# A change to a kernel

A Trainium2 kernel in Tile. Each change is traced through the code before it is run; then its result is given, and at the end why.

## The inputs

From the reference program:

~~~python
kernel_name = 'mk_adj_resnorm_d2_adj_512_b29884'
def setup_inputs(seed: int = 0):
    np.random.seed(seed)
    _w = jnp.asarray
    def _rec_inputs():
        import jax
        import jax.numpy as jnp
        _gk = jax.random.key(seed)
        x = -0.0005207 + 1.001 * jax.random.normal(jax.random.fold_in(_gk, 1), (4096, 512), jnp.float32)
        _a = jax.random.bernoulli(jax.random.fold_in(_gk, 2), 0.0078125, (4096, 4096))
        _af = _a.astype(jnp.float32)
        adj = _af
        return x, adj
    x, adj = _rec_inputs()
    def _L0_gnn_setup():
        import jax, jax.numpy as jnp
        import numpy as np
        N = 4096
        IN = 512
        D = 128
        H = 4
        SLOPE = 0.2
        NEG = -1e+30
        key = jax.random.key(seed)
        ks = jax.random.split(key, 8)
        stdv = 1.0 / np.sqrt(H * D)
        inputs = jax.random.normal(ks[0], (N, IN), jnp.float32)
        adjacency = jax.random.randint(ks[1], (N, N), 0, 2).astype(jnp.float32)
        weight = jax.random.uniform(ks[2], (IN, H * D), jnp.float32, -stdv, stdv)
        weight_u = jax.random.uniform(ks[3], (H, D, 1), jnp.float32, -1.0, 1.0)
        weight_v = jax.random.uniform(ks[4], (H, D, 1), jnp.float32, -1.0, 1.0)
        bias = jax.random.uniform(ks[5], (1, H * D), jnp.float32, -stdv, stdv)
        proj_w = jax.random.normal(ks[6], (IN, H * D), jnp.float32) * 0.02
        proj_b = jnp.zeros((H * D,), jnp.float32)
        return {'inputs': inputs, 'adjacency': adjacency, 'weight': weight, 'weight_u': weight_u, 'weight_v': weight_v, 'bias': bias, 'proj_w': proj_w, 'proj_b': proj_b}
    _L0_gnn_all = _L0_gnn_setup()
    _L0_gnn_in = {k: v for k, v in _L0_gnn_all.items() if k in ('weight', 'weight_u', 'weight_v', 'bias', 'proj_w', 'proj_b', )}
    del _L0_gnn_all
    def _L1_gnn_setup():
        import jax, jax.numpy as jnp
        import numpy as np
        N = 4096
        INPUT_DIM = 512
        KEY_DIM = 64
        OUT_DIM = 512
        N_HEADS = 8
        IDENTITY_BIAS = 0.01
        MASK_VAL = 1e+16
        def _xavier(key, shape, gain=np.sqrt(2.0)):
            std = gain * np.sqrt(2.0 / (shape[-2] + shape[-1]))
            return jax.random.normal(key, shape, dtype=jnp.float32) * np.float32(std)
        key = jax.random.key(seed)
        kx, ka, kk, kq, kv, ko = jax.random.split(key, 6)
        node_matrix = jax.random.normal(kx, (N, INPUT_DIM), dtype=jnp.float32)
        adjacency_matrix = jax.random.bernoulli(ka, 0.01, (N, N)).astype(jnp.float32)
        Wks = _xavier(kk, (N_HEADS, INPUT_DIM, KEY_DIM))
        Wqs = _xavier(kq, (N_HEADS, INPUT_DIM, KEY_DIM))
        Wvs = _xavier(kv, (N_HEADS, INPUT_DIM, KEY_DIM))
        Wo = _xavier(ko, (N_HEADS, KEY_DIM, OUT_DIM))
        return {'node_matrix': node_matrix, 'adjacency_matrix': adjacency_matrix, 'Wks': Wks, 'Wqs': Wqs, 'Wvs': Wvs, 'Wo': Wo}
    _L1_gnn_all = _L1_gnn_setup()
    _L1_gnn_in = {k: v for k, v in _L1_gnn_all.items() if k in ('Wks', 'Wqs', 'Wvs', 'Wo', )}
    del _L1_gnn_all
    return {
        "x": x,
        "adj": adj,
        "L0_gnn_weight": _L0_gnn_in["weight"],
        "L0_gnn_weight_u": _L0_gnn_in["weight_u"],
        "L0_gnn_weight_v": _L0_gnn_in["weight_v"],
        "L0_gnn_bias": _L0_gnn_in["bias"],
        "L0_gnn_proj_w": _L0_gnn_in["proj_w"],
        "L0_gnn_proj_b": _L0_gnn_in["proj_b"],
        "L1_gnn_Wks": _L1_gnn_in["Wks"],
        "L1_gnn_Wqs": _L1_gnn_in["Wqs"],
        "L1_gnn_Wvs": _L1_gnn_in["Wvs"],
        "L1_gnn_Wo": _L1_gnn_in["Wo"],
    }
~~~

## The kernel

This version passes the check below. Parts that the changes do not touch are left out, as marked.

~~~python
from contextlib import ExitStack
import concourse.bass as bass
import concourse.tile as tile
from concourse import mybir
from concourse.masks import make_identity
from concourse._compat import with_exitstack
F32 = mybir.dt.float32
BF16 = mybir.dt.bfloat16
I32 = mybir.dt.int32
F8 = mybir.dt.float8e4
AF = mybir.ActivationFunctionType
ALU = mybir.AluOpType
AX = mybir.AxisListType
DRAM = bass.MemoryType.DRAM
PSUM = bass.MemoryType.PSUM
P = 128
EPS = 1e-5
NEG = -1e30
SLOPE = 0.2
MASK_VAL = 1e16
IDENTITY_BIAS = 0.01
LOWEST = -3.0e38
F_MAX = 40.0
SUM_MIN = 1e-20
SUM_MAX = 1e30
class Later:
    def __init__(self):
        self.n = 0
        self.todo = []
    def at(self, steps, fn):
        self.todo.append((self.n + steps, fn))
    def step(self):
        self.n += 1
        due = [fn for n, fn in self.todo if n <= self.n]
        self.todo = [(n, fn) for n, fn in self.todo if n > self.n]
        for fn in due:
            fn()
    def flush(self):
        while self.todo:
            self.step()
# ... lines 41 to 57 left out
):
    nc = tc.nc
    N, D = x.shape
    H0, D0, _ = weight_u.shape
    H1, _, KD = wks.shape
    NT = N // P
    NG = NT // 4
    KC = D // P
    PW = 1024
    NP = N // PW
    BT = PW // P
    LA = 6
    HP = P // KD
    const = ctx.enter_context(tc.tile_pool(name="gconst", bufs=1))
    small = ctx.enter_context(tc.tile_pool(name="gsmall", bufs=3))
    dram = ctx.enter_context(tc.tile_pool(name="gdram", bufs=1, space=DRAM))
    ident = const.tile([P, P], F32, name="ident")
    make_identity(nc, ident)
    minus_half = const.tile([P, 1], F32, name="minus_half")
    nc.gpsimd.memset(minus_half, -0.5)
    base_d = [dram.tile([P, D], F32, name=f"base_d{i}") for i in range(NT)]
    x1_d = [dram.tile([P, D], F32, name=f"x1_d{i}") for i in range(NT)]
    q_d = [dram.tile([P, KC, 4, P], F32, name=f"q_d{g}") for g in range(NG)]
    def rows(src, g):
        return src[g * 4 * P:(g + 1) * 4 * P, :].rearrange("(t p) d -> p t d", p=P)
    def on_all_partitions(src, n):
        return bass.AP(tensor=src.tensor, offset=src.offset, ap=[[0, P], [1, n]])
    def layernorm(dst, y):
        st = small.tile([P, 6], F32, name="bn_st")
        nc.vector.bn_stats(st, y)
        mv = small.tile([P, 2], F32, name="bn_mv")
        nc.vector.bn_aggr(mv, st)
        ve = small.tile([P, 1], F32, name="bn_ve")
        nc.gpsimd.tensor_scalar(ve, mv[:, 1:2], EPS, None, op0=ALU.add)
        rs = small.tile([P, 1], F32, name="bn_rs")
        nc.gpsimd.tensor_tensor(rs, ve, minus_half, op=ALU.pow)
        nc.vector.tensor_scalar(dst, y, mv[:, 0:1], rs, op0=ALU.subtract, op1=ALU.mult)
    def transpose_group(dst, src, psum, tag):
        for c in range(KC):
            p = psum.tile([P, 4, P], F32, name=tag)
            for t in range(4):
                nc.tensor.transpose(p[:, t, :], src[:, t, c * P:(c + 1) * P], ident)
            if c % 2:
                nc.vector.tensor_copy(dst[:, c, :], p.rearrange("p t r -> p (t r)"))
            else:
                nc.scalar.activation(dst[:, c, :], p.rearrange("p t r -> p (t r)"), AF.Copy)
    def attention(heads, width, values, front, finish, ring, work, psum, copy_engine):
        pending = []
        state = {}
        def drain():
            if pending:
                pending.pop(0)()
        def products(i, h, c, k, pt):
            def go():
                o = state[i]["o"]
                for b in range(4):
                    j = c * BT + k * 4 + b
                    nc.tensor.matmul(o[:, h * width:(h + 1) * width], pt[:, b, :],
                                     values[:, j, h * width:(h + 1) * width],
                                     start=(j == 0), stop=(j == NT - 1))
                if h == heads - 1 and j == NT - 1:
                    s = state.pop(i)
                    finish(i, s["o"], s["nm"], s["sums"])
            return go
        def back(i, h, c):
            s = state[i]
            if h == 0 and c == 0:
                s["o"] = psum.tile([P, heads * width], F32, name="o_ps", bufs=1)
# ... lines 126 to 128 left out
            for k in range(BT // 4):
                p = psum.tile([P, 4, P], F32, name="t_ps", bufs=2)
# ... lines 131 to 133 left out
                pt = work.tile([P, 4, P], F32, name="pt", bufs=3)
# ... lines 135 to 141 left out
        for n in range(len(steps) + LA):
            if n < len(steps):
                i, h, c = steps[n]
                if h == 0 and c == 0:
                    state[i] = {
                        "nm": small.tile([P, heads], F32, name="nm"),
                        "sums": small.tile([P, heads, NP], F32, name="sums"),
                    }
                if c == 0:
                    mx = small.tile([P, NP], F32, name="mx")
                z = ring.tile([P, PW], F32, name="z")
# ... lines 153 to 161 left out
    def one_over_sums(sums, heads):
        total = small.tile([P, heads], F32, name="total")
        nc.vector.tensor_reduce(total, sums, AX.X, ALU.add)
        rinv = small.tile([P, heads], F32, name="rinv")
        nc.vector.reciprocal(rinv, total)
        return rinv
    with tc.tile_pool(name="l0", bufs=1) as l0:
        support = l0.tile([P, NT, D], F32, name="support")
        f1_b = l0.tile([P, H0, N], F32, name="f1_b")
        f2 = l0.tile([P, NT, H0], F32, name="f2")
        with tc.tile_pool(name="l0s", bufs=2) as sp, \
                tc.tile_pool(name="l0sp", bufs=2, space=PSUM) as ps:
            w_sb = sp.tile([P, KC, D], F32, name="w_sb", bufs=1)
            pw_sb = sp.tile([P, KC, D], F32, name="pw_sb", bufs=1)
            uv = sp.tile([P, 2, D], F32, name="uv", bufs=1)
            bb = sp.tile([P, 2, D], F32, name="bb", bufs=1)
            xs = {}
            def load_x(g):
                xs[g] = sp.tile([P, 4, D], F32, name="x_sb")
                nc.sync.dma_start(xs[g], rows(x, g))
# ... lines 182 to 189 left out
            for g in range(NG):
# ... lines 191 to 193 left out
                xT = sp.tile([P, KC, 4 * P], F32, name="xT")
                transpose_group(xT, xg, ps, "t_ps")
                f1 = sp.tile([P, 4, H0], F32, name="f1")
                for t in range(4):
                    i = 4 * g + t
                    s_ps = ps.tile([P, D], F32, name="s_ps")
# ... lines 200 to 202 left out
                    b_ps = ps.tile([P, D], F32, name="b_ps")
# ... lines 204 to 207 left out
                    for k, f in ((0, f1[:, t, :]), (1, f2[:, i, :])):
                        prod = sp.tile([P, H0, D0], F32, name="prod")
# ... lines 210 to 212 left out
                    base = sp.tile([P, D], F32, name="base")
# ... lines 214 to 216 left out
                for h in range(H0):
                    p = ps.tile([P, 4, P], F32, name="f_ps")
# ... lines 219 to 223 left out
        with tc.tile_pool(name="l0w", bufs=2) as wp, \
                tc.tile_pool(name="l0r", bufs=LA + 2) as ring, \
                tc.tile_pool(name="l0p", bufs=1, space=PSUM) as ps:
            adjs = {}
            bases = {}
            def load_adj(i, c):
                adjs[i, c] = wp.tile([P, PW], F32, name="adj_sb", bufs=NP + 1)
                nc.sync.dma_start(adjs[i, c], adj[i * P:(i + 1) * P, c * PW:(c + 1) * PW])
            def front0(i, h, c, z, m):
                if i == 0 and h == 0:
                    load_adj(0, c)
                if h == 1 and c == 0:
                    bases[i] = wp.tile([P, D], F32, name="y0")
# ... lines 237 to 242 left out
                pen = wp.tile([P, PW], F32, name="pen")
# ... lines 244 to 249 left out
            def finish0(i, o, nm, sums):
                rinv = one_over_sums(sums, H0)
                nc.vector.scalar_tensor_tensor(rinv, nm, -NEG, rinv, op0=ALU.not_equal,
                                               op1=ALU.mult)
                agg = wp.tile([P, H0, D0], F32, name="agg", bufs=1)
                nc.vector.tensor_mul(agg, o.rearrange("p (h d) -> p h d", h=H0),
                                     rinv[:, :, None].to_broadcast([P, H0, D0]))
                y = bases.pop(i)
                nc.vector.tensor_add(y, y, agg.rearrange("p h d -> p (h d)"))
                layernorm(y, y)
                nc.sync.dma_start(x1_d[i], y)
            attention(H0, D0, support, front0, finish0, ring, wp, ps, lambda k: "scalar")
    with tc.tile_pool(name="l1", bufs=1) as l1:
        kT = l1.tile([P, KC, N], F32, name="kT")
        v = l1.tile([P, NT, D], F32, name="v")
        wo_sb = l1.tile([P, KC, D], F32, name="wo_sb")
        nc.scalar.dma_start(wo_sb, wo.rearrange("(c a) k e -> (a k) c e", a=HP))
        with tc.tile_pool(name="l1s", bufs=2) as sp, \
                tc.tile_pool(name="l1sp", bufs=2, space=PSUM) as ps:
            w3 = {}
            for name, src in (("wk", wks), ("wv", wvs), ("wq", wqs)):
                w3[name] = sp.tile([P, KC, H1, KD], F32, name=name, bufs=1)
# ... lines 272 to 276 left out
            def load_x1(g):
                x1s[g] = sp.tile([P, 4, D], F32, name="x1_sb")
                for t in range(4):
                    nc.sync.dma_start(x1s[g][:, t, :], x1_d[4 * g + t])
            load_x1(0)
            for g in range(NG):
                if g + 1 < NG:
                    load_x1(g + 1)
                xT = sp.tile([P, KC, 4 * P], F32, name="x1T", bufs=1)
                transpose_group(xT, x1s.pop(g), ps, "t_ps")
                qg = sp.tile([P, KC, 4 * P], F32, name="q_sb", bufs=1)
                for m in range(KC):
                    k_ps = ps.tile([P, 4 * P], F32, name="k_ps")
# ... lines 290 to 293 left out
                    q_ps = ps.tile([P, 4 * P], F32, name="q_ps")
# ... lines 295 to 299 left out
                for t in range(4):
                    v_ps = ps.tile([P, D], F32, name="v_ps")
# ... lines 302 to 305 left out
        with tc.tile_pool(name="l1w", bufs=2) as wp, \
                tc.tile_pool(name="l1r", bufs=LA + 2) as ring, \
                tc.tile_pool(name="l1p", bufs=1, space=PSUM) as ps:
# ... lines 309 to 311 left out
            def load_q(i):
                qs[i] = wp.tile([P, KC, P], F32, name="qT")
                nc.sync.dma_start(qs[i], q_d[i // 4][:, :, i % 4, :])
            def load_pen(i, c):
                a = wp.tile([P, PW], F32, name="pen_sb", bufs=NP + 1)
                nc.sync.dma_start(a, adj[i * P:(i + 1) * P, c * PW:(c + 1) * PW])
                d = i * P - c * PW
                diag = 0 <= d < PW
                if diag:
                    nc.vector.tensor_tensor(a[:, d:d + P], a[:, d:d + P], ident, op=ALU.max)
                nc.gpsimd.tensor_scalar(a, a, -1.0, MASK_VAL, op0=ALU.add, op1=ALU.mult)
                if diag:
                    nc.vector.scalar_tensor_tensor(a[:, d:d + P], ident, IDENTITY_BIAS,
                                                   a[:, d:d + P], op0=ALU.mult, op1=ALU.add)
                pens[i, c] = a
            def front1(i, h, c, z, m):
# ... lines 328 to 331 left out
                if h == 1 and c == 0:
                    x1t[i] = wp.tile([P, D], F32, name="y1")
# ... lines 334 to 337 left out
                s_ps = ps.tile([P, PW], F32, name="s_ps", bufs=2)
# ... lines 339 to 348 left out
            def finish1(i, o, nm, sums):
                rinv = one_over_sums(sums, H1)
                o_sb = wp.tile([P, H1, KD], F32, name="o_sb", bufs=1)
# ... lines 352 to 354 left out
                t_ps = ps.tile([P, KC, P], F32, name="m_ps")
                for c in range(KC):
                    nc.tensor.transpose(t_ps[:, c, :], flat[:, c * P:(c + 1) * P], ident)
                oT = wp.tile([P, KC, P], F32, name="oT", bufs=1)
                nc.vector.tensor_copy(oT, t_ps)
                y_ps = ps.tile([P, D], F32, name="m_ps")
# ... lines 361 to 386 left out
):
    nc = tc.nc
    N, D = x.shape
    H0, D0, _ = weight_u.shape
    H1, _, KD = wks.shape
    NT = N // P
    G = 512
    NG = N // G
    GT = G // P
    KC = D // P
    HP = P // KD
    NP1 = H1 // HP
    CH = 8
    NCH = NT // CH
    W0 = D0 + 1
    W = 1024
    NW = N // W
    WT = W // P
    CJ = 4
    NCJ = NT // CJ
    BK = 3
    MS = 64
    MA = 32
    ctx.enter_context(tc.manual_schedule())
    main = ctx.enter_context(ExitStack())
    const = main.enter_context(tc.tile_pool(name="const", bufs=1))
    small = main.enter_context(tc.tile_pool(name="small", bufs=6))
    dram = main.enter_context(tc.tile_pool(name="dram", bufs=1, space=DRAM))
    ident = const.tile([P, P], F32, name="ident")
    make_identity(nc, ident)
    minus_half = const.tile([P, 1], F32, name="minus_half")
    nc.gpsimd.memset(minus_half, -0.5)
    ones = const.tile([P, KD], F32, name="ones")
    nc.gpsimd.memset(ones, 1.0)
    ident_e = const.tile([P, P], F32, name="ident_e")
    nc.vector.tensor_scalar(ident_e, ident, 1.0100501670841679, None, op0=ALU.mult)
    most = const.tile([P, NG * NP1], F32, name="most")
    total = const.tile([P, NG * NP1], F32, name="total")
    base_d = [dram.tile([P, D], F32, name=f"base_d{i}") for i in range(NT)]
    x1_d = [dram.tile([P, D], F32, name=f"x1_d{i}") for i in range(NT)]
    sup_d = [dram.tile([P, NT, W0], F32, name=f"sup_d{h}") for h in range(H0)]
    fr_d = [dram.tile([2, H0, W], F32, name=f"fr_d{w}") for w in range(NW)]
    adj_d = [[dram.tile([W, CJ * P], BF16, name=f"adj_d{w}_{c}") for c in range(NCJ)]
             for w in range(NW)]
    x1T_d = [dram.tile([P, KC, G], F32, name=f"x1T_d{g}") for g in range(NG)]
    k_d = [[dram.tile([P, 2, G], F32, name=f"k_d{m}_{c}") for c in range(NCH)]
           for m in range(NP1)]
    v_d = [[dram.tile([P, CH, P], F32, name=f"v_d{m}_{c}") for c in range(NCH)]
           for m in range(NP1)]
    q_d = [[dram.tile([P, G], F32, name=f"q_d{m}_{g}") for g in range(NG)]
           for m in range(NP1)]
    def on_all_partitions(src, n):
        return bass.AP(tensor=src.tensor, offset=src.offset, ap=[[0, P], [1, n]])
    def normal_factors(y):
        st = small.tile([P, 6], F32, name="bn_st")
        nc.vector.bn_stats(st, y)
        mv = small.tile([P, 2], F32, name="bn_mv")
        nc.vector.bn_aggr(mv, st)
        ve = small.tile([P, 1], F32, name="bn_ve")
        nc.gpsimd.tensor_scalar(ve, mv[:, 1:2], EPS, None, op0=ALU.add)
        rs = small.tile([P, 1], F32, name="bn_rs")
        nc.gpsimd.tensor_tensor(rs, ve, minus_half, op=ALU.pow)
        nb = small.tile([P, 1], F32, name="bn_nb")
# ... lines 450 to 452 left out
    def wait_by_tile(name, bufs, **kw):
        return tc.tile_pool(name=name, bufs=bufs, reuse_waits="tile", **kw)
    span = const.tile([P, NG, 4], F32, name="span")
    right = main.enter_context(ExitStack())
    xp = right.enter_context(tc.tile_pool(name="xp", bufs=2, space=PSUM, side="right"))
    later = Later()
    with tc.tile_pool(name="l0", bufs=NG) as l0, \
            tc.tile_pool(name="l0t", bufs=NCJ) as adjT_p, \
            tc.tile_pool(name="l0w", bufs=2) as wp, \
            tc.tile_pool(name="op", bufs=6, space=PSUM) as op:
        LA = 3
# ... lines 464 to 468 left out
        def narrow(w, c):
            if w:
                token = small.tile([P, 1], F32, name="token")
                nc.vector.memset(token, 0.0)
                seen = small.tile([P, 1], F32, name="seen")
                nc.gpsimd.tensor_copy(seen, token)
            nc.gpsimd.dma_start(adj_d[w][c],
                                adj[w * W:(w + 1) * W, c * CJ * P:(c + 1) * CJ * P])
        def turn_in0(w, c):
            stage[w, c] = adjT_p.tile([P, CJ, W], BF16, name="stage", bufs=2)
            nc.sync.dma_start_transpose(stage[w, c], adj_d[w][c])
        def shrink(w, c, k):
            if k == 0:
                adjT[w, c] = pools[w % 2][0].tile([P, CJ, W], F8, name="adjT", bufs=NCJ)
            nc.scalar.activation(adjT[w, c][:, k, :], stage[w, c][:, k, :], AF.Copy,
                                 saturate=False)
        def values(n, g):
            sup[n, g] = pools[n % 2][1].tile([P, GT, W0], F32, name="sup_t", bufs=NG)
            return sup[n, g]
        def load_fr(w, h):
            fr_t[w, h] = wp.tile([P, 2, W], F32, name="fr_t")
            src = fr_d[w]
            nc.sync.dma_start(
                fr_t[w, h],
                bass.AP(tensor=src.tensor, offset=src.offset + h * W,
                        ap=[[0, P], [H0 * W, 2], [1, W]]))
        def front(w, h, j):
            fr = fr_t[w, h]
            if j % 2 == 0:
                z = wp.tile([P, 2, W], F8, name="z")
# ... lines 499 to 502 left out
                az = wp.tile([P, 2, W], F8, name="az")
# ... lines 504 to 507 left out
            p = wp.tile([P, W], F32, name="p", bufs=LA + 1)
# ... lines 509 to 512 left out
        with tc.tile_pool(name="l0s", bufs=2) as sp:
            w_sb = [sp.tile([P, D], F32, name=f"w_sb{c}", bufs=1) for c in range(KC)]
            pw_sb = [sp.tile([P, D], F32, name=f"pw_sb{c}", bufs=1) for c in range(KC)]
            uv = sp.tile([P, 2, D], F32, name="uv", bufs=1)
            bb = sp.tile([P, 2, D], F32, name="bb", bufs=1)
            xs = {}
            def load_x(g):
                for t in range(GT):
                    i = g * GT + t
                    xs[i] = sp.tile([P, D], F32, name="x_sb", bufs=3 * GT)
                    nc.sync.dma_start(xs[i], x[i * P:(i + 1) * P, :])
# ... lines 524 to 533 left out
            def factors(g, s4):
                t0, t1 = g * GT, (g + 1) * GT
                a = sp.tile([P, GT, H0], F32, name="aj")
                nc.scalar.activation(a, fs[g][:, 0], AF.Exp)
                dj[g] = l0.tile([P, GT, H0], F32, name="dj")
                nc.scalar.activation(dj[g], fs[g][:, 0], AF.Exp, scale=SLOPE - 1.0)
                fr = sp.tile([P, 2, H0, GT], F32, name="fr")
# ... lines 541 to 555 left out
                def rest():
                    p = op.tile([P, G], F32, name="o_ps")[0:2 * H0 * GT, 0:P]
                    nc.tensor.transpose(p, fr.rearrange("p k h t -> p (k h t)"), ident)
                    row = sp.tile([2 * H0 * GT, P], F32, name="fr_row")
                    nc.vector.tensor_copy(row, p)
                    r0 = g * G % W
                    nc.sync.dma_start(
                        fr_d[g * G // W][:, :, r0:r0 + G].rearrange(
                            "k h (t r) -> (k h) t r", r=P), row)
# ... lines 565 to 572 left out
            beside.setdefault(NT - 2, []).append(lambda: [front(*u) for u in steps[0:LA]])
            xTs = {}
            def turn_x(g, c):
                if c == 0:
                    xTs[g] = sp.tile([P, KC, G], F32, name="xT")
                p = xp.tile([P, GT, P], F32, name="x_ps")
                for t in range(GT):
                    nc.tensor.transpose(p[:, t, :], xs[g * GT + t][:, c * P:(c + 1) * P], ident)
                dst = xTs[g][:, c, :]
                if c % 2:
                    nc.vector.tensor_copy(dst, p.rearrange("p t r -> p (t r)"))
                else:
                    nc.scalar.activation(dst, p.rearrange("p t r -> p (t r)"), AF.Copy)
            for c in range(KC):
                turn_x(0, c)
            for g in range(NG):
                xg = [xs[g * GT + t] for t in range(GT)]
                xT = xTs.pop(g)
                if g == 0:
                    nc.gpsimd.tensor_add(bb[:, 0, :], bb[:, 0, :], bb[:, 1, :])
                for t in range(GT):
                    nc.gpsimd.tensor_tensor(xg[t], xg[t], bb[:, 0, :], op=ALU.add)
                fs[g] = l0.tile([P, 2, GT, H0], F32, name="f")
                s4 = sp.tile([P, GT, H0, W0], F32, name="s4")
                for t in range(GT):
                    i = g * GT + t
                    if t == 1 and g + 2 < NG:
                        load_x(g + 2)
                    for fn in beside.get(i, []):
                        fn()
                    s_ps = op.tile([P, G], F32, name="o_ps")
                    for c in range(KC):
                        nc.tensor.matmul(s_ps, xT[:, c, t * P:(t + 1) * P], w_sb[c],
                                         start=(c == 0), stop=(c == KC - 1))
                    if g + 1 < NG:
                        turn_x(g + 1, t)
                    b_ps = op.tile([P, G], F32, name="o_ps")
                    for c in range(KC):
                        nc.tensor.matmul(b_ps, xT[:, c, t * P:(t + 1) * P], pw_sb[c],
                                         start=(c == 0), stop=(c == KC - 1))
                    nc.scalar.activation(s4[:, t, :, 0:D0],
                                         s_ps.rearrange("p (h d) -> p h d", h=H0), AF.Copy)
                    for k in range(2):
                        prod = sp.tile([P, H0, D0], F32, name="prod")
# ... lines 617 to 620 left out
                    base = sp.tile([P, D], F32, name="base", bufs=4)
                    nc.vector.tensor_tensor(base, b_ps, xg[t], op=ALU.add)
                    nc.sync.dma_start(base_d[i], base)
                    later.step()
                factors(g, s4)
            later.flush()
        turn_p = right.enter_context(wait_by_tile("turn", 2, side="right"))
        wk = turn_p.tile([P, KC, H1, KD], F32, name="wk", bufs=1)
        xTs = {}
        def load_w(dst, src, c):
            nc.sync.dma_start(dst[:, c], src[:, c * P:(c + 1) * P, :].rearrange("h p k -> p h k"))
        def load_xT(g):
            xTs[g] = turn_p.tile([P, KC, G], F32, name="xT1")
            nc.sync.dma_start(xTs[g], x1T_d[g])
        with wait_by_tile("l0v", 2) as vp:
            pools[1] = vp, vp
            def beside_unit(w, h, j):
                n = w * H0 + h
                if j == 2 * LA and n + 1 < len(passes):
                    w1, h1 = passes[n + 1]
                    load_fr(w1, h1)
                    for g in range(NG):
                        nc.sync.dma_start(values(n + 1, g), sup_d[h1][:, g * GT:(g + 1) * GT, :])
                u = h * NT + j
                if w + 1 < NW:
                    for c in range(NCJ):
                        if u == 20 + 10 * c:
# ... lines 648 to 650 left out
                        for k in range(CJ):
                            if u == 58 + 9 * c + 4 * k // 3:
                                shrink(w + 1, c, k)
                elif u % 4 == 0 and NT <= u < NT + 4 * KC:
                    load_w(wk, wks, (u - NT) // 4)
                elif h == H0 - 1 and j in (NT // 2, NT // 2 + CJ):
                    load_xT((j - NT // 2) // CJ)
            def finish(w, h, o):
                if h == 0:
                    agg_t[w] = turn_p.tile([P, WT, H0, D0], F32, name="agg", bufs=1)
                rinv = {}
                def invert(k):
                    width = min(BK, WT - k * BK)
                    den = small.tile([P, BK], F32, name="den")
                    nc.vector.tensor_scalar(den[:, 0:width], o[k][:, 0:width, D0], 1e-30, None,
                                            op0=ALU.max)
                    rinv[k] = small.tile([P, BK], F32, name="rinv")
                    nc.vector.reciprocal(rinv[k][:, 0:width], den[:, 0:width])
                def divide(t):
                    k, b = t // BK, t % BK
                    nc.scalar.activation(agg_t[w][:, t, h, :], o[k][:, b, 0:D0], AF.Copy,
                                         scale=rinv[k][:, b:b + 1])
                for k in range(len(o)):
                    later.at(2, lambda k=k: invert(k))
                for t in range(WT):
                    later.at(4 + t, lambda t=t: divide(t))
                    if h == H0 - 1:
                        later.at(5 + t, lambda t=t: add_base(w, t))
                        later.at(12 + 3 * t // 2, lambda t=t: close(w, t))
            def add_base(w, t):
                nc.gpsimd.dma_start(agg_t[w][:, t].rearrange("p h d -> p (h d)"),
                                    base_d[w * WT + t], accum_op=ALU.add)
            def close(w, t):
                i = w * WT + t
                y = agg_t[w][:, t].rearrange("p h d -> p (h d)")
                rs, nb = normal_factors(y)
                def normalise():
                    nc.scalar.activation(y, y, AF.Identity, bias=nb, scale=rs)
                    nc.sync.dma_start(x1_d[i], y)
                later.at(6, normalise)
                later.at(8 if w + 1 < NW else 11, lambda: turn(y, i))
            def turn(y, i):
                p = xp.tile([P, KC, P], F32, name="x_ps")
                for c in range(KC):
                    nc.tensor.transpose(p[:, c, :], y[:, c * P:(c + 1) * P], ident)
                later.at(2, lambda: turned(p, i))
            def turned(p, i):
                x1T = turn_p.tile([P, KC, P], F32, name="x1T", bufs=4)
                nc.scalar.activation(x1T, p, AF.Copy)
                nc.sync.dma_start(x1T_d[i // GT][:, :, i % GT * P:(i % GT + 1) * P], x1T)
            for n, (w, h, j) in enumerate(steps):
# ... lines 702 to 704 left out
                if j == 0:
                    o_t[w, h] = [op.tile([P, G], F32, name="o_ps")[:, 0:BK * W0].rearrange(
# ... lines 707 to 714 left out
                if j == NT - 1:
                    finish(w, h, o_t.pop((w, h)))
                later.step()
            for _ in range(4 + WT):
                later.step()
    with wait_by_tile("l1", 1) as l1, wait_by_tile("l1a", 2) as lp, \
            wait_by_tile("l1p", 3, space=PSUM) as ps:
        wo_sb = l1.tile([P, KC, D], F32, name="wo_sb")
        nc.scalar.dma_start(wo_sb, wo.rearrange("(c a) k e -> (a k) c e", a=HP))
        kt, vt, qt, at, mdt, pt, q_sum, o_t, o_sb, a_sum, on_t = ({} for _ in range(11))
        def turn_in(dst, g, j0):
            r = g * G % W
            nc.sync.dma_start_transpose(dst, adj_d[g * G // W][j0 // CJ][r:r + G, :])
        def load_adjT(g, c):
            at[g, c] = lp.tile([P, CH, G], BF16, name="adjT1", bufs=NCH + 2)
            for n in range(0, CH, CJ):
                turn_in(at[g, c][:, n:n + CJ, :], g, c * CH + n)
        def load_md(g):
            mdb = lp.tile([P, GT, G], BF16, name="mdb", bufs=1)
            turn_in(mdb, g, g * GT)
            mdt[g] = lp.tile([P, GT, G], F32, name="md")
            nc.gpsimd.dma_start(mdt[g], mdb)
        def finish_md(g):
            for t in range(GT):
                d = mdt[g][:, t, t * P:(t + 1) * P]
                nc.vector.tensor_tensor(d, d, ident_e, op=ALU.max)
        def load_kv(g, m, c):
            kt[g, m, c] = lp.tile([P, 2 * G], F32, name="k_sb", bufs=3)
            nc.sync.dma_start(kt[g, m, c], k_d[m][c].rearrange("p a r -> p (a r)"))
            vt[g, m, c] = lp.tile([P, CH, P], F32, name="v_sb", bufs=3)
            nc.sync.dma_start(vt[g, m, c], v_d[m][c])
        def load_q(g, m):
            qt[g, m] = lp.tile([P, G], F32, name="q_sb")
            nc.sync.dma_start(qt[g, m], q_d[m][g])
        with wait_by_tile("l1s", 2) as sp:
            wq = sp.tile([P, KC, H1, KD], F32, name="wq", bufs=1)
            wv = sp.tile([P, KC, H1, KD], F32, name="wv", bufs=1)
# ... lines 752 to 755 left out
            def keys_or_queries(g, w, dst):
                for m in range(0, NP1, 2):
                    s = ps.tile([P, HP, G], F32, name="s_ps")
                    for n in range(2):
                        for c in range(KC):
                            nc.tensor.matmul(s[:, n, :], w[:, c, (m + n) * P:(m + n + 1) * P],
                                             xTs[g][:, c, :], start=(c == 0), stop=(c == KC - 1))
                    kq = sp.tile([P, HP, G], F32, name="kq")
                    if w is wk:
                        nc.vector.tensor_copy(kq, s)
                    else:
                        nc.scalar.activation(kq, s, AF.Copy, scale=float(KD) ** -0.5)
                    for n in range(2):
                        nc.sync.dma_start(dst[m + n][g // 2][:, g % 2, :] if w is wk
                                          else dst[m + n][g], kq[:, n, :])
                    later.step()
                    later.step()
            def all_values(g):
                vg = sp.tile([P, GT, D], F32, name="vg")
                for t in range(0, GT, 2):
                    v2 = ps.tile([P, HP, G], F32, name="s_ps")
                    for n in range(2):
                        for c in range(KC):
                            nc.tensor.matmul(v2[:, n, :],
                                             xTs[g][:, c, (t + n) * P:(t + n + 1) * P],
                                             wv[:, c, :], start=(c == 0), stop=(c == KC - 1))
                    nc.scalar.activation(vg[:, t, :], v2[:, 0, :], AF.Copy)
                    nc.vector.tensor_copy(vg[:, t + 1, :], v2[:, 1, :])
                    later.step()
                    later.step()
                for m in range(NP1):
                    nc.sync.dma_start(v_d[m][g // 2][:, g % 2 * GT:(g % 2 + 1) * GT, :],
                                      vg[:, :, m * P:(m + 1) * P])
            keys_or_queries(0, wk, k_d)
            keys_or_queries(1, wk, k_d)
            for g in range(NG):
                if g and g + 1 < NG:
                    load_xT(g + 1)
                if g == NG - 3:
                    load_md(0)
                    load_adjT(0, 0)
                    load_q(0, 0)
                    load_kv(0, 0, 0)
                if g == NG - 2:
                    for c in range(1, NCH):
                        load_adjT(0, c)
                if g == NG - 1:
                    finish_md(0)
                if g > 1:
                    keys_or_queries(g, wk, k_d)
                keys_or_queries(g, wq, q_d)
                all_values(g)
                xTs.pop(g)
            later.flush()
        right.close()
        with wait_by_tile("l1w", 2) as wp, wait_by_tile("l1o", 1, space=PSUM) as op:
            NB = 3
            later = Later()
            pairs = [(g, m) for g in range(NG) for m in range(NP1)]
            units = [(g, m, j) for g, m in pairs for j in range(NT)]
            index = {u: n for n, u in enumerate(units)}
            def loads(u):
                n = index[u]
                g, m, j = u
                if j % CH == 0:
                    if n + CH < len(units):
                        g1, m1, j1 = units[n + CH]
                        if j1 == 0:
                            load_q(g1, m1)
                        load_kv(g1, m1, j1 // CH)
                    if m == NP1 - 1 and g + 1 < NG:
                        load_adjT(g + 1, j // CH)
                if m == 1 and j == 0 and g + 1 < NG:
                    load_md(g + 1)
                if m == 2 and j == 0 and g + 1 < NG:
                    finish_md(g + 1)
            def scores(g, m, j):
                loads((g, m, j))
                s = ps.tile([P, HP, G], F32, name="s_ps")
                a = j % CH * P
                k = kt[g, m, j // CH]
                for c in range(0, P, MS):
                    for e in range(HP):
                        r = slice(e * KD, (e + 1) * KD)
                        nc.tensor.matmul(s[c:c + MS, e, :], k[r, a + c:a + c + MS],
                                         qt[g, m][r, :], start=True, stop=True)
                return s
            def both_heads(j):
                return j % 2 == 0 and j % 16 != 14
            def weigh(g, m, j, s):
                nc.scalar.activation(s, s, AF.Exp)
                p = wp.tile([P, HP, G], F32, name="p1", bufs=10)
                if j // GT == g:
                    mask = mdt[g][:, j % GT, None, :]
                else:
                    mask = at[g, j // CH][:, j % CH, None, :]
                nc.vector.tensor_tensor(p, s, mask.to_broadcast([P, HP, G]), op=ALU.mult)
                pt[g, m, j] = p
            def add_up(g, m, j):
                if j < 2:
                    return
                p = pt[g, m, j]
                if j == 2:
                    q_sum[g, m] = wp.tile([P, HP, G], F32, name="q_sum")
                    q = q_sum[g, m]
                    nc.gpsimd.tensor_tensor(q, pt[g, m, 0], p, op=ALU.add)
                    nc.gpsimd.tensor_tensor(q[:, 1, :], q[:, 1, :], pt[g, m, 1][:, 1, :],
                                            op=ALU.add)
                    return
                q = q_sum[g, m]
                if both_heads(j):
                    nc.gpsimd.tensor_tensor(q, q, p, op=ALU.add)
                    return
                nc.gpsimd.tensor_tensor(q[:, 1, :], q[:, 1, :], p[:, 1, :], op=ALU.add)
                if j == 3:
                    a_sum[g, m] = op.tile([P, G], F32, name="a_ps")
                    nc.vector.tensor_tensor(a_sum[g, m], pt[g, m, 1][:, 0, :], p[:, 0, :],
                                            op=ALU.add)
                else:
                    a = a_sum[g, m]
                    nc.vector.tensor_tensor(a, a, p[:, 0, :], op=ALU.add)
                if j == NT - 1:
                    part = wp.tile([P, G], F32, name="a_sb")
# ... lines 879 to 881 left out
            def products(g, m, j):
                if j == 0:
                    o_t[g, m] = op.tile([P, G], F32, name="o1_ps")
                o = o_t[g, m]
                p = pt[g, m, j]
                v = vt[g, m, j // CH]
                for c in range(0, P, MA):
                    r = slice(c, c + MA)
                    nc.tensor.matmul(o[r, :], v[:, j % CH, r], p[:, c // KD, :],
                                     start=(j == 0), stop=(j == NT - 1))
            def all_sums(g, m, s):
                q = q_sum.pop((g, m))
                for c in range(0, P, MA):
                    nc.tensor.matmul(s[c:c + MA, :], ones[:, 0:MA], q[:, c // KD, :],
                                     start=True, stop=True)
            def divide(g, m, s):
                if m == 0:
                    on_t[g] = wp.tile([P, NP1, G], F32, name="on")
                n = index[g, m, 0] // NT
                den = wp.tile([P, G], F32, name="den1")
                nc.scalar.activation(den, s, AF.Copy, accum_out=total[:, n:n + 1])
                r = wp.tile([P, G], F32, name="r1")
                def invert(t):
                    a = slice(t * P, (t + 1) * P)
                    nc.vector.reciprocal(r[:, a], den[:, a])
                def rest():
                    nc.scalar.activation(den, r, AF.Copy, accum_out=most[:, n:n + 1])
                    nc.gpsimd.tensor_tensor(on_t[g][:, m, :], o_sb.pop((g, m)), r, op=ALU.mult)
                for t in range(GT):
                    later.at(1 + t, lambda t=t: invert(t))
                later.at(GT + 2, rest)
            def divide_at_once(g, m, s):
                n = index[g, m, 0] // NT
                r = wp.tile([P, G], F32, name="r1")
                o = o_sb.pop((g, m))
                for t in range(GT):
                    a = slice(t * P, (t + 1) * P)
                    nc.vector.reciprocal(r[:, a], s[:, a])
                    nc.vector.tensor_tensor(on_t[g][:, m, a], o[:, a], r[:, a], op=ALU.mult)
                for src, sums in ((s, total), (r, most)):
                    den = wp.tile([P, G], F32, name="den1")
                    nc.scalar.activation(den, src, AF.Copy, accum_out=sums[:, n:n + 1])
            def project(g, t, s, ms=range(NP1)):
                for m in ms:
                    nc.tensor.matmul(s, on_t[g][:, m, t * P:(t + 1) * P], wo_sb[:, m, :],
                                     start=(m == 0), stop=(m == NP1 - 1))
            def close1(g, t, s):
                i = g * GT + t
                y = wp.tile([P, D], F32, name="y1", bufs=4)
                nc.sync.dma_start(y, x1_d[i])
                nc.vector.tensor_tensor(y, y, s, op=ALU.add)
                rs, nb = normal_factors(y)
                def normalise():
                    nc.scalar.activation(y, y, AF.Identity, bias=nb, scale=rs)
                    nc.sync.dma_start(out[i * P:(i + 1) * P, :], y)
                later.at(6, normalise)
# ... lines 938 to 940 left out
            last_pair = [list(range(a, b)) for a, b in zip(ends, ends[1:])]
            tiles = [(g, t) for g in range(NG) for t in range(GT)]
            last = []
            def step(batch, extra_sum, extra_tile):
                got = [scores(*u) for u in batch]
                if extra_sum or extra_tile:
                    extra = ps.tile([P, HP, G], F32, name="s_ps")
                if extra_sum:
                    all_sums(*extra_sum, extra[:, 0, :])
                if extra_tile:
                    project(*extra_tile, extra[:, 1, :])
                for u, su in zip(batch, got):
                    weigh(*u, su)
                if extra_tile:
                    close1(*extra_tile, extra[:, 1, :])
                if extra_sum:
                    divide(*extra_sum, extra[:, 0, :])
                for u in batch:
                    add_up(*u)
                for g, m, j in last:
                    products(g, m, j)
                for g, m, j in last:
                    if j == NT - 1:
                        o_sb[g, m] = wp.tile([P, G], F32, name="o_sb")
                        nc.scalar.activation(o_sb[g, m], o_t.pop((g, m)), AF.Copy)
                last[:] = batch
                later.step()
            for n, (g, m) in enumerate(pairs):
                for js in per_pair if n + 1 < len(pairs) else last_pair:
                    whole = len(js) == NB
                    step([(g, m, j) for j in js],
                         None if whole or n < 1 else pairs[n - 1],
                         None if whole or n < NP1 + 1 else tiles[n - NP1 - 1])
            step([], None, None)
            step([], None, tiles[-5])
            for _ in range(4):
                later.step()
            den_ps = ps.tile([P, HP, G], F32, name="s_ps")[:, 0, :]
            all_sums(*pairs[-1], den_ps)
            y_ps = [op.tile([P, G], F32, name=name) for name in ("o1_ps", "a_ps")]
            for n in range(2):
                project(*tiles[n - 4], y_ps[n], range(NP1 - 1))
            divide_at_once(*pairs[-1], den_ps)
            for n in range(2):
                project(*tiles[n - 4], y_ps[n], [NP1 - 1])
                close1(*tiles[n - 4], y_ps[n])
                later.step()
            for t in tiles[-2:]:
                step([], None, t)
            later.flush()
    with tc.tile_pool(name="fin", bufs=1) as fin, \
            tc.tile_pool(name="finp", bufs=1, space=PSUM) as ps:
        ok = fin.tile([P, 8], F32, name="ok")
        ends = fin.tile([P, 6], F32, name="ends")
# ... lines 995 to 999 left out
        for n, (value, limit, op) in enumerate((
                (ends[:, 2:3], F_MAX, ALU.is_le), (ends[:, 3:4], F_MAX, ALU.is_le),
                (ends[:, 4:5], -F_MAX, ALU.is_ge), (ends[:, 5:6], -F_MAX, ALU.is_ge),
                (ends[:, 0:1], SUM_MAX, ALU.is_le), (ends[:, 1:2], 1.0 / SUM_MIN, ALU.is_le))):
            nc.vector.tensor_scalar(ok[:, n:n + 1], value, limit, None, op0=op)
        all_ok = fin.tile([P, 1], F32, name="all_ok")
        nc.vector.tensor_reduce(all_ok, ok[:, 0:6], AX.X, ALU.min)
        count = ps.tile([1, 1], F32, name="count")
        nc.tensor.matmul(count, all_ok, ones[:, 0:1], start=True, stop=True)
        count_i = fin.tile([1, 1], I32, name="count_i")
        nc.vector.tensor_copy(count_i, count)
# ... lines 1011 to 1015 left out
_INS = ['x', 'adj', 'L0_gnn_weight', 'L0_gnn_weight_u', 'L0_gnn_weight_v', 'L0_gnn_bias',
        'L0_gnn_proj_w', 'L0_gnn_proj_b', 'L1_gnn_Wks', 'L1_gnn_Wqs', 'L1_gnn_Wvs', 'L1_gnn_Wo']
_OUTS = [((4096, 512), 'float32')]
def kernel(**inputs):
# ... lines 1020 to 1026 left out
    for name in _INS:
        a = _np.ascontiguousarray(inputs[name])
        arrays[f"in_{name}_dram"] = a
        args.append(nc.dram_tensor(f"in_{name}_dram", a.shape, _mybir.dt.from_np(a.dtype), kind="ExternalInput").ap())
    for i, (shape, dtype) in enumerate(_OUTS):
        dt = _mybir.dt.from_np(_np.dtype(dtype))
        args.append(nc.dram_tensor(f"out_{i}_dram", shape, dt, kind="ExternalOutput").ap())
# ... lines 1034 to 1039 left out
~~~

## The check

Each version is built for the chip and then run in the instruction-level simulator with its race detector on. The run must end, and the outputs must be finite and agree with the reference within bounds. A version can fail by a data race, a semaphore race, a deadlock, NaN or inf, wrong values, a read of memory that it has not written, or a refusal by the build. The simulator fills memory that was never written with NaN and refuses most reads of bytes that still belong to an earlier tile. Tile gives a tile its slot at its first write; tiles of one tag take their slots in the order in which the code first writes them, while other ready work may be reordered; a deadlock over slots is found when the kernel is built.

## Change 1, to the kernel above

~~~diff
--- before.py
+++ after.py
@@ -604,12 +604,14 @@
                     for c in range(KC):
                         nc.tensor.matmul(s_ps, xT[:, c, t * P:(t + 1) * P], w_sb[c],
                                          start=(c == 0), stop=(c == KC - 1))
-                    if g + 1 < NG:
+                    if g + 1 < NG and t == GT - 1:
                         turn_x(g + 1, t)
                     b_ps = op.tile([P, G], F32, name="o_ps")
                     for c in range(KC):
                         nc.tensor.matmul(b_ps, xT[:, c, t * P:(t + 1) * P], pw_sb[c],
                                          start=(c == 0), stop=(c == KC - 1))
+                    if g + 1 < NG and t < GT - 1:
+                        turn_x(g + 1, t)
                     nc.scalar.activation(s4[:, t, :, 0:D0],
                                          s_ps.rearrange("p (h d) -> p h d", h=H0), AF.Copy)
                     for k in range(2):
@@ -644,7 +646,7 @@
                 u = h * NT + j
                 if w + 1 < NW:
                     for c in range(NCJ):
-                        if u == 20 + 10 * c:
+                        if u == 16 + 8 * c:
                             narrow(w + 1, c)
                         if u == 44 + 9 * c:
                             turn_in0(w + 1, c)
@@ -972,9 +974,9 @@
                          None if whole or n < 1 else pairs[n - 1],
                          None if whole or n < NP1 + 1 else tiles[n - NP1 - 1])
             step([], None, None)
+            for _ in range(3):
+                later.step()
             step([], None, tiles[-5])
-            for _ in range(4):
-                later.step()
             den_ps = ps.tile([P, HP, G], F32, name="s_ps")[:, 0, :]
             all_sums(*pairs[-1], den_ps)
             y_ps = [op.tile([P, G], F32, name=name) for name in ("o1_ps", "a_ps")]
~~~

### Trace

1. The diff, hunk by hunk.
 - Hunk 1: `turn_x(g + 1, t)` for t = 0..2 moves behind the `b_ps` matmuls; t = 3 stays. It touches tags `x_ps` (2 slots), `o_ps` (6) and `xT` (2).
 - Hunk 2: `narrow(w + 1, c)` fires at u = 16 + 8c instead of 20 + 10c. It touches `adj_d`, `token` and `seen` (6 slots each).
 - Hunk 3: in the tail, four `later.step()` after `step([], None, tiles[-5])` become three before it. It touches deferred work, `on_t`, `s_ps` and `y1`.

2. Hunk 1: is xT complete and raw before use? GT = 4 and KC = 4. In group 0, `turn_x(1, 0)` to `turn_x(1, 3)` still run in order, and the first creates `xTs[1]`. The bias add into `xg[t]` for group 1 comes at the start of group 1, after all four. `xTs.pop(g)` finds its entry. The last group, g = 7, makes no call before or after. The data closes.

3. Hunk 1 slots: the `x_ps` order is unchanged, and each tile is copied out within its own `turn_x`. The `o_ps` order is also unchanged: `s_ps` then `b_ps`. The `s_ps` reader still follows within the same t. `xTs[g + 1]` takes the slot of group g - 1, whose matmuls are already issued. No new wait points forward.

4. Hunk 2: NCJ = 8, so narrows fall at u = 16, 24, ..., 72, and `turn_in0` reads at 44, 53, ..., 107. For c = 0, 16 precedes 44; for c = 4, 48 precedes 80; for c = 7, 72 precedes 107. Each `adj_d[w][c]` keeps its writer before its reader, and Tile orders the DRAM tile. The gpsimd copy of `token` waits only for the memset just before it. Six slots suffice, since each token is used up at once. This closes; `beside_unit` is partly left out, but both trigger counts are printed.

5. Hunk 3, first question: is `on_t[7][:, 2, :]` written before `project(..., range(NP1 - 1))` reads it? It is written by `rest`, due 6 counts after `divide` of pairs[30]. The batches of `last_pair` depend on left-out `ends`. Take the worst place, the final batch, at count K. That step gives K+1, the empty step K+2, three steps K+5, and the tiles[-5] step K+6. `rest` is due at K+6 and runs there, before the projection. This closes with no margin.

6. Does `tiles[-5]` = (6, 3) have its inputs? `on_t[6]` was finished during group 7, and `on` has two slots, for g = 6 and 7. It closes.

7. Next question: are four `y1` slots enough in the new tail? `close1` writes `y = wp.tile([P, D], F32, name="y1", bufs=4)` by a sync DMA, and holds y until `later.at(6, normalise)`. That callback does the scalar activation and `nc.sync.dma_start(out[...], y)`.
 Old tail, with B = tiles[-5] closed at count M: its step gives M+1, four more give M+5. C = tiles[-4] closes, then the step to M+6 runs B's normalise. D closes at M+6, E at M+7, F at M+8. F, the fifth tile from B, finds B's last access already issued.
 New tail: B closes at M, then M+1. C closes at M+1, then M+2. D closes at M+2, then M+3. E = tiles[-2] closes at M+3, then M+4. F = tiles[-1] closes at M+4. B's normalise is due at M+6.

8. Can F find another slot? B, C, D and E fill all four, and none has had its normalise issued: they are due at M+6, M+7, M+8 and M+9. The earlier tile (6, 2) is done: at worst it closed at M-5 and normalised at M+1, so E gets its slot. F needs B's. Inside `step`, `close1` precedes `later.step()`, and that call would only reach M+5. B's normalise comes in `later.flush()`, behind F's load.

9. Might the scheduler lift B's normalise ahead? `ctx.enter_context(tc.manual_schedule())` covers this code, so instructions keep the written order. F's load waits for B's store to `out`, and that store stands behind F's load on the same sync queue. The load cannot start until the store is done, and the store cannot be issued until the load is past. That is a cycle over the slot.

10. Other tail tags: `bn_rs` and `bn_nb` have six slots for five live tiles, B to F. `s_ps` has three, and its readers are issued in their own steps. Neither adds a fault.

11. Weighing: hunks 1 and 2 hold, and hunk 3's `on_t` timing holds exactly. The `y1` count fails on fixed numbers, five live tiles against four slots, whatever the left-out batch split is. The forecast is a deadlock over a slot, most likely found at the build. The remaining doubt is whether manual scheduling allows any reordering.

Verdict before the run: it deadlocks (chance of passing: 5 in 100).

### Result

The version deadlocked.

~~~text
DeadlockException: Deadlock detected!
Tile y1_26143 (needed by I-26144, InstDMACopy from kernel.py::933) is waiting for a slot of tag 'y1' (without tag= or offset=, a tile's tag is its name) of pool 'l1w' (bufs=4); all of that tag's slots are held by y1_26049, y1_26090, y1_26105, y1_26124.
If the tiles on a line above must be live at the same time, raise bufs= for their tag or give some of them another tag.
  line 1036, in kernel: with _tile.TileContext(nc) as tc:
~~~

## Trying a fix

Steps 7 to 9 found it. `y1_26143` is F, `tiles[-1]`; holders `y1_26049`, `y1_26090`, `y1_26105` and `y1_26124` are B to E, filling `bufs=4`. F's load stands at M+4, B's normalise at M+6: two counts are owed, and supplying them needs no extra SBUF.

~~~diff
--- before.py
+++ after.py
@@ -978,4 +978,6 @@
                 later.step()
             step([], None, tiles[-5])
+            for _ in range(2):
+                later.step()
             den_ps = ps.tile([P, HP, G], F32, name="s_ps")[:, 0, :]
             all_sums(*pairs[-1], den_ps)
~~~

B closes at M, and its step and the two added ones reach M+3. C closes there, D at M+4, E at M+5; the step after E reaches M+6 and issues B's store before F's load. Four slots then suffice. The three early steps stay, no tile is added, and (6, 2) is released well before E. The order around `on_t`, `o1_ps` and `a_ps` is unchanged. What remains is a second fault hidden by the early stop, in hunk 1 or 2. Chance of passing: 92 in 100.

The patched version passed the check.

The run confirms that with the two added counts the build ends and the check passes; the patched version was not run on a chip. The patch cures the slot cycle for the check. It gives up part of hunk 3: the next tile closes three counts behind `tiles[-5]`, against one in change 1 and five before it, and the tail has five bare steps, against three in change 1 and four before it. Two steps before `for t in tiles[-2:]:` would mend it by the same count. Neither hunk 1 nor hunk 2 was tested alone.

## Why change 1 failed

A slot of tag `y1` is released only after its tile's last access in written order, here the store in `normalise`. The printed code under `tc.manual_schedule()` gives that order, and the message names the four tiles that hold the slots. Before the change, the four bare steps after `step([], None, tiles[-5])`, together with that step's own count and the count after the next tile, brought its normalise out before the last tile opened.

On a chip. The build stops while the instructions are being ordered, so no program exists and nothing reaches a chip.

The trace in hindsight. The forecast was right, by the right cause. Steps 7 to 9 decided it, by counting five tiles against four slots.

Step 5 rests on the left-out `ends` and takes the worst place for the last sum. Its "no margin", and "timing holds exactly" in step 11, hold for that case; the real margin cannot be read from the printed lines.

The result settles the doubt about reordering: the scheduler did not lift the normalise ahead of the load. The failing build, which was not run, says nothing of races or values in hunks 1 and 2. The patched version carries both unchanged, with the three early steps, and passed, so the check finds no fault in them together.

To carry over. When steps of a deferred-work queue are moved or removed in a manually scheduled kernel, count at each opening of a tile the tiles of its tag whose last access is not yet emitted, the new one included. Where those last accesses stand behind the new tile's first write on the same queue, as here, that count must not exceed `bufs`.
